# A change to a kernel

A Trainium2 kernel in raw Bass. Each change is traced through the code before it is run; then its result is given, and at the end why.

## The inputs

From the reference program:

~~~python
kernel_name = 'mk_adj_seq_d4_adj_r2_a514d2'
~~~

The reference program's inputs, by name, type and shape:

~~~text
x: float32 [64, 128, 256]
adj: float32 [64, 128, 128]
L0_gnn_Wq: float32 [256, 256]
L0_gnn_bq: float32 [256]
L0_gnn_Wk: float32 [256, 256]
L0_gnn_bk: float32 [256]
L0_gnn_Wv: float32 [256, 256]
L0_gnn_bv: float32 [256]
L0_gnn_Wo: float32 [256, 256]
L0_gnn_bo: float32 [256]
L0_gnn_gamma: float32 [256]
L0_gnn_beta: float32 [256]
L1_gnn_fc_w: float32 [256, 256]
L1_gnn_fc_b: float32 [256]
L1_gnn_q_w: float32 [1, 256]
L1_gnn_q_b: float32 [1]
L1_gnn_k_w: float32 [1, 256]
L1_gnn_k_b: float32 [1]
L2_gnn_W_q: float32 [256, 256]
L2_gnn_b_q: float32 [256]
L2_gnn_W_k: float32 [256, 256]
L2_gnn_b_k: float32 [256]
L2_gnn_W_v: float32 [256, 256]
L2_gnn_b_v: float32 [256]
L2_gnn_w_g: float32 [512]
L2_gnn_b_g: float32 []
L3_gnn_W_fc: float32 [256, 256]
L3_gnn_b_fc: float32 [256]
L3_gnn_w_q: float32 [256, 1]
L3_gnn_b_q: float32 [1]
L3_gnn_w_k: float32 [256, 1]
L3_gnn_b_k: float32 [1]
~~~

## The kernel

This version passes the check below. Parts that the changes do not touch are left out, as marked.

~~~python
from contextlib import ExitStack
import concourse.bass as bass
from concourse import mybir
FP32 = mybir.dt.float32
FP32R = mybir.dt.float32r
BF16 = mybir.dt.bfloat16
ALU = mybir.AluOpType
ACT = mybir.ActivationFunctionType
AX = mybir.AxisListType
B, N, D, H = 64, 128, 256, 8
DK = D // H
P = 128
KT = D // P
HPT = P // DK
HPR = HPT // 2
PAIRS = B // 2
PN = 2 * N
DX = D + 2
LATE = 4
CHUNKS = 8
LN_EPS = 1e-05
ADJ_MIN = 1e-08
ADJ_EPS = 1e-09
MASKED = 1e9
LEAKY = 0.01
W_SLOTS = ["q0", "k0", "v0", "o0", "fc1", "q2", "k2", "v2", "fc3"]
B_SLOTS = ["v0", "o0", "fc1", "v2", "fc3"]
def wait(eng, sem, value):
    if isinstance(value, int) and value <= 0:
        return
    eng.wait_ge(sem, value)
def steps(eng, first, last, even_first, even_end, emit):
    for t in range(first, even_first):
        emit(t, t % 2)
    with eng.Fori(even_first, even_end - 1, 2) as t:
        emit(t, 0)
        emit(t + 1, 1)
    for t in range(even_end, last + 1):
        emit(t, t % 2)
def head(s):
    half, m, r = s // HPT, s % HPT // HPR, s % HPR
    return m * HPT + half * HPR + r
def within(t, lo, hi):
    return not isinstance(t, int) or lo <= t < hi
def build(nc, x, adj, weights, fc_rev, qk_w, bias_cols, bias_rows, qk_b, gamma, beta, w_g, b_g, eye, out):
    ctx = ExitStack()
    with ctx:
        def sb(name, shape, dt=FP32):
            return ctx.enter_context(nc.sbuf_tensor(name, shape, dt))
        def sem(name):
            return ctx.enter_context(nc.semaphore(name))
        X = sb("X", [P, B * D])
        ADJ = sb("ADJ", [P, B * N])
# ... lines 54 to 64 left out
        QT = sb("QT", [P, 2, KT, PN])
        KBD = sb("KBD", [P, 2, KT, 2, HPR, N])
        V = sb("V", [P, 2, 2, H, DK])
        ones32 = sb("ones32", [P, DK])
        negmax = sb("negmax", [P, 2, H])
        adjw = sb("adjw", [P, 2, 2, N])
        node_b = sb("node_b", [P, 2, 2, 2])
        log_adj = sb("log_adj", [P, 2, 2, N])
        edge_b = sb("edge_b", [P, 2, 2, N])
        att = sb("att", [P, 2, H, N])
        attT = sb("attT", [P, 2, H, N])
        asum = sb("asum", [P, 2, H])
        rsum = sb("rsum", [P, 2, H])
        rsumT = sb("rsumT", [P, 2, KT, N])
        oT = sb("oT", [P, KT, PN])
        onorm = sb("onorm", [P, 2, D])
        oT_hi = sb("oT_hi", [P, KT, PN], FP32R)
        oT_lo = sb("oT_lo", [P, KT, PN], FP32R)
# ... lines 83 to 87 left out
        mhalf = sb("mhalf", [P, 1])
        eps_col = sb("eps_col", [P, 1])
        ln_eps = sb("ln_eps", [P, 1])
        spare = att[:, :, :, :].rearrange("p a h n -> p (a h n)")
        VX = spare[:, 0:4 * DX].rearrange("p (a j d) -> p a j d", a=2, j=2)
        mbias, logit, leaky = (spare[:, 4 * DX + n * PN:4 * DX + (n + 1) * PN].rearrange("p (j n) -> p j n", j=2)
                               for n in range(3))
# ... lines 95 to 98 left out
        bank = [ctx.enter_context(nc.psum_tensor(f"bank{n}", [P, 512], FP32)) for n in range(4)]
        SC = ctx.enter_context(nc.psum_tensor("SC", [P, H, N], FP32))
        AT = ctx.enter_context(nc.psum_tensor("AT", [P, H, N], FP32))
        XO, QK, VY, PV = bank
# ... lines 103 to 109 left out
        prepared = sem("prepared")
        stored = sem("stored")
        xfinal = [sem(f"xfinal{l}") for l in range(4)]
        G = B // CHUNKS
# ... lines 114 to 136 left out
        def slot(names, name):
            return names.index(name)
        FC = [slot(W_SLOTS, "fc1"), slot(W_SLOTS, "fc3")]
        WV2 = slot(W_SLOTS, "v2")
        FB = [slot(B_SLOTS, "fc1"), slot(B_SLOTS, "fc3")]
# ... lines 142 to 153 left out
        def scalar_prep(act):
# ... lines 155 to 167 left out
            for s in (0, 2):
                nc.scalar.mul(bcol[:, s, :], bcol[:, s, :], float(DK) ** -0.5).then_inc(prepared, 1)
            act.wait_ge(prepared, PREPARED)
            for c in range(LATE, CHUNKS):
                act.dma_start(Xg[:, G * c:G * (c + 1), :],
                              x[G * c:G * (c + 1)].rearrange("g p d -> p g d")).then_inc(load_x[c], 16)
        def gpsimd_prep(pool):
            nc.gpsimd.memset(KBD[:, :, :, :, :, :], 0.0).then_inc(prepared, 1)
            nc.gpsimd.memset(ones32[:, :], 1.0).then_inc(prepared, 1)
            nc.gpsimd.memset(mhalf[:, :], -0.5).then_inc(prepared, 1)
            nc.gpsimd.memset(eps_col[:, :], ADJ_EPS).then_inc(prepared, 1)
            nc.gpsimd.memset(ln_eps[:, :], LN_EPS).then_inc(prepared, 1)
            nc.gpsimd.memset(row_raw[:, :, D:DX], 0.0).then_inc(prep_p, 1)
            nc.gpsimd.memset(ones3[:, :], 0.0).then_inc(prep_p, 1)
            pool.wait_ge(prep_p, 2)
            for r in (0, 32, 64):
                nc.gpsimd.memset(ones3[r:r + 1, :], 1.0).then_inc(prepared, 1)
        def tensor_prep(pe):
            pe.wait_ge(load_c, 11 * 16)
# ... lines 187 to 240 left out
        PREPARED = 2 + 5 + 3 + 1 + 2 + 1 + 3
# ... lines 242 to 266 left out
        def attention(layer):
            L = f"{layer}"
# ... lines 269 to 275 left out
            k_ready, k_done_a, k_done_v = sem("k_ready" + L), sem("k_done_a" + L), sem("k_done_v" + L)
            v_ready, v_done = sem("v_ready" + L), sem("v_done" + L)
            s_ready, max_done = sem("s_ready" + L), sem("max_done" + L)
            exp_half, mul_half = sem("exp_half" + L), sem("mul_half" + L)
            at_ready, at_done = sem("at_ready" + L), sem("at_done" + L)
            pv_ready, rec_done, norm_done = sem("pv_ready" + L), sem("rec_done" + L), sem("norm_done" + L)
            adj_ready = sem("adj_ready" + L)
# ... lines 283 to 286 left out
            log_done, kb_ready, edge_done = sem("log_done" + L), sem("kb_ready" + L), sem("edge_done" + L)
            sum_done, copied, back_ready = sem("sum_done" + L), sem("copied" + L), sem("back_ready" + L)
            VB = [VY, XO]
            final = xfinal[layer]
            def start(eng):
                if layer:
                    eng.wait_ge(xfinal[layer - 1], B)
                else:
                    eng.wait_ge(prepared, PREPARED)
            progs["sync"].append(lambda sp: (start(sp), stage_x(sp, layer, staged, xt_ready)))
            def split_out(pool, pair):
                wait(pool, ot_hi, pair + 1)
                nc.gpsimd.tensor_tensor(oT_lo[:, :, :], oT[:, :, :], oT_hi[:, :, :].bitcast(FP32),
                                        ALU.subtract).then_inc(ot_lo, 1)
            def add_x(t, par):
                for j in range(2):
                    g = 2 * t + j
                    xg = X[:, bass.ds(g * D, D)]
                    wait(nc.gpsimd, norm_done, g + 1)
                    nc.gpsimd.tensor_tensor(xg, onorm[:, j, :], xg, ALU.add).then_inc(final, 1)
            def pool_step(t, par):
                if within(t, 1, PAIRS + 1):
                    inverse_std(t - 1)
                if within(t, 0, PAIRS):
                    split_out(nc.gpsimd, t)
            def inverse_std(t):
                for j in range(2):
                    g = 2 * t + j
                    wait(nc.gpsimd, mv_done, g + 1)
                    nc.gpsimd.tensor_tensor(veps[:, j, :], mv[:, j, 1:2], ln_eps[:, :], ALU.add)\
                        .then_inc(ve_done, 1)
                    wait(nc.gpsimd, ve_done, g + 1)
                    wait(nc.gpsimd, final, g - 1)
                    nc.gpsimd.tensor_tensor(rstd[:, j, :], veps[:, j, :], mhalf[:, :], ALU.pow)\
                        .then_inc(rstd_done, 1)
            def pool_prog(pool):
                if normed:
                    start(pool)
                    steps(pool, 0, PAIRS, 2, PAIRS, pool_step)
                else:
                    start(pool)
                    steps(pool, 0, PAIRS - 1, 2, PAIRS, add_x)
            progs["gpsimd"].append(pool_prog)
            def transpose_x(pe, i, par):
                pe.wait_ge(staged[par], 8 * (i - par) + 16)
                wait(pe, xt_lo, i)
                if not normed:
                    wait(pe, edge_done, 2 * i)
                for k in range(KT):
                    for j in range(2):
                        mm = nc.tensor.transpose(XO[:, k * PN + j * N:k * PN + (j + 1) * N],
                                                 xin[:, par, j, k * P:(k + 1) * P], ident[:, :])
                mm.then_inc(xt_ready, 1)
            def project_out(pe, pair):
                pe.wait_ge(ot_hi, pair + 1)
                pe.wait_ge(ot_lo, pair + 1)
                wait(pe, v_done, pair + 3 if not isinstance(pair, int) else min(pair + 3, PAIRS))
                wo = slot(W_SLOTS, "o0")
                for j in range(2):
                    o = VY[:, j * D:(j + 1) * D]
                    nc.tensor.matmul(o, ones3[:, :], brow[:, slot(B_SLOTS, "o0"), 0:D], start=True, stop=False)
                    for k in range(KT):
                        mm = matmul3(o, oT_hi[:, k, j * N:(j + 1) * N], oT_lo[:, k, j * N:(j + 1) * N],
                                     w_hi[:, wo, k, 0:D], w_lo[:, wo, k, 0:D], False, k == KT - 1)
                mm.then_inc(y_ready, 1)
            def project_v(pe, t, par):
                if normed:
                    wait(pe, res_done, 2 * (t - 2))
                else:
                    wait(pe, xt_lo, t + 1)
                    wait(pe, edge_done, 2 * t)
                wait(pe, v_done, t)
                for j in range(2):
                    o = VY[:, j * D:(j + 1) * D] if normed else VB[j][:, 0:DX]
                    mm = projected(o, t, j, wv, bv, D if normed else DX, par)
                mm.then_inc(v_ready, 1)
            def spread_keys(pe, t, par):
                pe.wait_ge(v_done, t + 1)
                for j in range(2):
                    mm = nc.tensor.transpose(VB[j][:, 3 * N:4 * N],
                                             node_b[:, par, j, 1:2].broadcast_to([P, P]), ident[:, :])
                mm.then_inc(kb_ready, 1)
            def project_t(o_bank, w, par, ready):
                for m in range(KT):
                    for k in range(KT):
                        mm = matmul3(o_bank[:, m * PN:(m + 1) * PN],
                                     w_hi[:, w, k, m * P:(m + 1) * P], w_lo[:, w, k, m * P:(m + 1) * P],
                                     xT_hi[:, par, k, :], xT_lo[:, par, k, :], k == 0, k == KT - 1)
                mm.then_inc(ready, 1)
            def scores(pe, g, j, par):
                if normed:
                    wait(pe, exp_half, 2 * g)
                else:
                    wait(pe, sum_done, g)
                for m in range(KT):
                    for half in range(2):
                        rows = slice(half * HPR * DK, (half + 1) * HPR * DK)
                        at = half * HPT + m * HPR
                        mm = nc.tensor.matmul(SC[:, at:at + HPR, :].rearrange("p h n -> p (h n)"),
                                              QT[rows, par, m, j * N:(j + 1) * N],
                                              KBD[rows, par, m, j, :, :].rearrange("p h n -> p (h n)"),
                                              start=True, stop=True)
                mm.then_inc(s_ready, 1)
            def transpose_att(pe, g, j):
                wait(pe, mul_half if normed else exp_half, 2 * g + 2)
                wait(pe, at_done, g)
                for h in range(H):
                    mm = nc.tensor.transpose(AT[:, h, :], att[:, j, h, :], ident[:, :])
                mm.then_inc(at_ready, 1)
            def values(pe, g, j, par):
                wait(pe, at_done, g + 1)
                wait(pe, norm_done, g)
                for s in range(H):
                    m, r = head(s) // HPT, head(s) % HPT
                    rows = slice(r * DK, (r + 1) * DK)
                    mm = nc.tensor.matmul(PV[rows, m * N:(m + 1) * N], V[:, par, j, head(s), :],
                                          attT[:, j, s, :], start=True, stop=True)
                    if normed:
                        mm = nc.tensor.matmul(PV[rows, D + m * N:D + (m + 1) * N], ones32[:, :],
                                              attT[:, j, s, :], start=True, stop=True)
                mm.then_inc(pv_ready, 1)
            def transpose_back(pe, g, j):
                wait(pe, copied, g + 1)
                for m in range(KT):
                    mm = nc.tensor.transpose(PV[:, D + m * P:D + (m + 1) * P], oT[:, m, j * N:(j + 1) * N],
                                             ident[:, :])
                mm.then_inc(back_ready, 1)
            def pe_step(t, par):
# ... lines 415 to 428 left out
                    wait(pe, k_done_a, t)
                    wait(pe, k_done_v, t)
                    project_t(QK, wq, par, q_ready)
                if not normed and last:
                    transpose_back(pe, bp - 1, 0)
                if last:
                    transpose_att(pe, bp, 1)
                if normed and more:
                    transpose_x(pe, t + 1, 1 - par)
                if proj:
                    project_v(pe, t, par)
                    if not normed:
                        pe.wait_ge(q_done, t + 1)
                        project_t(QK, wk, par, k_ready)
                if last:
                    pe.wait_ge(v_done, t - 1)
                    values(pe, bp, 1, par)
                if here:
                    scores(pe, b, 1, 1 - par)
                if not normed and last:
                    transpose_back(pe, bp, 1)
                if proj:
                    if normed:
                        pe.wait_ge(q_done, t + 1)
                        project_t(QK, wk, par, k_ready)
                    else:
                        spread_keys(pe, t, par)
                if here:
                    transpose_att(pe, a, 0)
                if not normed and more:
                    transpose_x(pe, t + 1, 1 - par)
                if normed and last:
                    project_out(pe, t - 2)
                if here:
                    pe.wait_ge(v_done, t)
                    values(pe, a, 0, 1 - par)
            def pe_prog(pe):
                start(pe)
                transpose_x(pe, 0, 0)
                steps(pe, 0, PAIRS + 1, 4, PAIRS - 2, pe_step)
            progs["tensor"].append(pe_prog)
            def exps(act, g, j, hf):
                if hf == 0:
                    act.wait_ge(max_done, g + 1)
                    wait(act, at_ready, g - 1)
                    if not normed:
                        wait(act, rec_done, g - 1)
                for s in range(hf * HPT, (hf + 1) * HPT):
                    if normed:
                        ins = nc.scalar.activation(att[:, j, s, :], SC[:, s, :], ACT.Exp,
                                                   bias=negmax[:, j, s:s + 1])
                    else:
                        h = head(s)
                        ins = nc.scalar.activation(att[:, j, s, :], att[:, j, s, :], ACT.Exp,
                                                   bias=negmax[:, j, s:s + 1], accum_out=asum[:, j, h:h + 1])
                ins.then_inc(exp_half, 1)
            def evac_att(act, g, j):
                act.wait_ge(at_ready, g + 1)
                wait(act, pv_ready, g - 1)
                nc.scalar.copy(attT[:, j, :, :], AT[:, :, :]).then_inc(at_done, 1)
            def evac_x(act, i, par):
                act.wait_ge(xt_ready, i + 1)
                wait(act, k_ready, i - 1)
                wait(act, v_ready, i - 1)
                nc.scalar.copy(xT_hi[:, par, :, :], XO[:, :].rearrange("p (k n) -> p k n", k=KT))\
                    .then_inc(xt_hi, 1)
            def evac_q(act, t, par):
                act.wait_ge(q_ready, t + 1)
                wait(act, s_ready, 2 * (t - 1))
                for m in range(KT):
                    ins = nc.scalar.activation(QT[:, par, m, :], QK[:, m * PN:(m + 1) * PN], ACT.Identity,
                                               bias=bcol[:, cq, m:m + 1], scale=float(DK) ** -0.5)
                ins.then_inc(q_done, 1)
            def evac_k(act, t, par):
                act.wait_ge(k_ready, t + 1)
                wait(act, s_ready, 2 * (t - 1))
                for m in range(KT):
                    for r in range(2):
                        q = slice(r * DK, (r + 1) * DK)
                        ins = nc.scalar.activation(
                            KBD[q, par, m, :, r % HPR, :], QK[q, m * PN:(m + 1) * PN].rearrange("p (j n) -> p j n", j=2),
                            ACT.Identity, bias=bcol[q, ck, m:m + 1])
                ins.then_inc(k_done_a, 1)
            def evac_v(act, t, par):
                act.wait_ge(v_ready, t + 1)
                wait(act, pv_ready, 2 * (t - 1))
                if normed:
                    nc.scalar.copy(V[:, par, :, :, 0:DK],
                                   VY[:, :].rearrange("p (j h d) -> p j h d", j=2, h=H)).then_inc(v_done, 1)
                    return
                wait(act, edge_done, 2 * (t - 1))
                for j in range(2):
                    nc.scalar.copy(V[:, par, j, :, 0:DK], VB[j][:, 0:D].rearrange("p (h d) -> p h d", h=H))
                    ins = nc.scalar.copy(node_b[:, par, j, :], VB[j][:, D:DX])
                ins.then_inc(v_done, 1)
            def log_edges(act, t, par):
                wait(act, edge_done, 2 * (t - 1))
                nc.scalar.activation(log_adj[:, par, :, :].rearrange("p j n -> p (j n)"),
                                     ADJ[:, bass.ds(t * PN, PN)], ACT.Ln, bias=eps_col[:, :])\
                    .then_inc(log_done, 1)
            def high_out(act, pair):
                wait(act, norm_done, 2 * pair + 2)
                wait(act, y_ready, pair)
                nc.scalar.copy(oT_hi[:, :, :], oT[:, :, :]).then_inc(ot_hi, 1)
            def act_step(t, par):
                act = nc.scalar
                a, b, bp = 2 * (t - 1), 2 * (t - 1) + 1, 2 * (t - 1) - 1
                proj = within(t, 0, PAIRS)
                here = within(t, 1, PAIRS + 1)
                last = within(t, 2, PAIRS + 2)
                more = within(t, -1, PAIRS - 1)
                if normed:
                    if here:
                        exps(act, a, 0, 0)
                    if last:
                        evac_att(act, bp, 1)
                    if here:
                        exps(act, a, 0, 1)
                    if more:
                        evac_x(act, t + 1, 1 - par)
                    if proj:
                        evac_q(act, t, par)
                        evac_v(act, t, par)
                    if last:
                        high_out(act, t - 2)
                    if here:
                        exps(act, b, 1, 0)
                        exps(act, b, 1, 1)
                        evac_att(act, a, 0)
                    if proj:
                        evac_k(act, t, par)
                else:
                    if proj:
                        evac_q(act, t, par)
# ... lines 563 to 581 left out
                evac_x(act, 0, 0)
                steps(act, 0, PAIRS + 1, 4, PAIRS - 2, act_step)
            progs["scalar"].append(act_prog)
            def add_edges(dve, g, j, epar):
                dve.wait_ge(s_ready, g + 1)
                dve.wait_ge(edge_done, g + 1)
                wait(dve, at_ready, g - 1)
                nc.vector.tensor_tensor(att[:, j, :, :], SC[:, :, :],
                                        edge_b[:, epar, j, :].unsqueeze(1).broadcast_to([P, H, N]),
                                        ALU.add).then_inc(sum_done, 1)
            def head_max(dve, g, j):
                wait(dve, exp_half, 2 * (g - 1))
                if normed:
                    dve.wait_ge(s_ready, g + 1)
                    src = SC[:, :, :]
                else:
                    dve.wait_ge(sum_done, g + 1)
                    src = att[:, j, :, :]
                nc.vector.tensor_reduce(negmax[:, j, :], src, AX.X, ALU.max, negate=True)\
                    .then_inc(max_done, 1)
            def edge_bias(dve, t, par):
                dve.wait_ge(kb_ready, t + 1)
                dve.wait_ge(log_done, t + 1)
                wait(dve, sum_done, 2 * (t - 1))
                for j in range(2):
                    nc.vector.scalar_tensor_tensor(edge_b[:, par, j, :], VB[j][:, 3 * N:4 * N],
                                                   node_b[:, par, j, 0:1], log_adj[:, par, j, :],
                                                   ALU.add, ALU.add).then_inc(edge_done, 1)
            def clip_adj(dve, t, par):
                wait(dve, mul_half, 4 * (t - 1))
                nc.vector.tensor_scalar(adjw[:, par, :, :].rearrange("p j n -> p (j n)"),
                                        ADJ[:, bass.ds(t * PN, PN)], ADJ_MIN, None, ALU.max)\
                    .then_inc(adj_ready, 1)
            def weigh(dve, g, j, t, par, hf):
                if hf == 0:
                    dve.wait_ge(adj_ready, t)
                dve.wait_ge(exp_half, 2 * g + 1 + hf)
                part = att[:, j, hf * HPT:(hf + 1) * HPT, :]
                nc.vector.tensor_tensor(part, part, adjw[:, par, j, :].unsqueeze(1).broadcast_to([P, HPT, N]),
                                        ALU.mult).then_inc(mul_half, 1)
            def normalise(dve, g, j, pair):
                dve.wait_ge(pv_ready, g + 1)
                half = [PV[:, n * D:(n + 1) * D].rearrange("p (m n) -> p m n", m=KT) for n in range(2)]
                nc.vector.reciprocal(rsumT[:, j, :, :], half[1]).then_inc(rec_done, 1)
                dve.wait_ge(rec_done, g + 1)
                wait(dve, ot_lo, pair)
                nc.vector.tensor_tensor(oT[:, :, j * N:(j + 1) * N], half[0], rsumT[:, j, :, :],
                                        ALU.mult).then_inc(norm_done, 1)
            def reciprocals(dve, g, j):
                wait(dve, norm_done, g - 1)
                wait(dve, exp_half, 2 * g + 2)
                nc.vector.reciprocal(rsum[:, j, :], asum[:, j, :]).then_inc(rec_done, 1)
            def copy_out(dve, g, j):
                dve.wait_ge(pv_ready, g + 1)
                wait(dve, back_ready, g - 1)
                nc.vector.tensor_copy(oT[:, :, j * N:(j + 1) * N],
                                      PV[:, 0:D].rearrange("p (m n) -> p m n", m=KT)).then_inc(copied, 1)
            def finish(dve, g, j):
                wait(dve, back_ready, g + 1)
                wait(dve, rec_done, g + 1)
                wait(dve, final, g - 1)
                nc.vector.tensor_tensor(onorm[:, j, :].rearrange("p (h d) -> p h d", h=H),
                                        PV[:, D:2 * D].rearrange("p (h d) -> p h d", h=H),
                                        rsum[:, j, :].unsqueeze(2).broadcast_to([P, H, DK]),
                                        ALU.mult).then_inc(norm_done, 1)
            def low_x(dve, i, par):
                dve.wait_ge(xt_hi, i + 1)
                nc.vector.tensor_tensor(xT_lo[:, par, :, :], XO[:, :].rearrange("p (k n) -> p k n", k=KT),
                                        xT_hi[:, par, :, :].bitcast(FP32), ALU.subtract).then_inc(xt_lo, 1)
            def residual(dve, pair):
                dve.wait_ge(y_ready, pair + 1)
                for j in range(2):
                    g = 2 * pair + j
                    wait(dve, final, g - 1)
                    nc.vector.tensor_tensor(yres[:, j, :], VY[:, j * D:(j + 1) * D],
                                            X[:, bass.ds(g * D, D)], ALU.add).then_inc(res_done, 1)
            def moments(dve, pair):
                for j in range(2):
                    g = 2 * pair + j
                    dve.wait_ge(res_done, g + 1)
                    nc.vector.bn_stats(stats[:, j, :], yres[:, j, :]).then_inc(st_done, 1)
            def aggregate_waits(dve, pair):
                dve.wait_ge(st_done, 2 * pair + 2)
                wait(dve, z_done, 2 * pair)
                wait(dve, ve_done, 2 * pair)
            def aggregate(dve, pair):
                for j in range(2):
                    nc.vector.bn_aggr(mv[:, j, :], stats[:, j, :]).then_inc(mv_done, 1)
            def center(dve, pair):
                for j in range(2):
                    g = 2 * pair + j
                    dve.wait_ge(mv_done, g + 1)
                    nc.vector.scalar_tensor_tensor(yres[:, j, :], yres[:, j, :], mv[:, j, 0:1], gamma_b[:, :],
                                                   ALU.subtract, ALU.mult).then_inc(z_done, 1)
            def scale_shift(dve, pair):
                for j in range(2):
                    g = 2 * pair + j
                    dve.wait_ge(z_done, g + 1)
                    dve.wait_ge(rstd_done, g + 1)
                    nc.vector.scalar_tensor_tensor(X[:, bass.ds(g * D, D)], yres[:, j, :], rstd[:, j, :],
                                                   beta_b[:, :], ALU.mult, ALU.add).then_inc(final, 1)
            def evac_k_dve(dve, t, par):
                dve.wait_ge(k_ready, t + 1)
                wait(dve, s_ready, 2 * (t - 1))
                for m in range(KT):
                    for r in range(2, HPT):
                        q = slice(r * DK, (r + 1) * DK)
                        ins = nc.vector.tensor_scalar(
                            KBD[q, par, m, :, r % HPR, :], QK[q, m * PN:(m + 1) * PN].rearrange("p (j n) -> p j n", j=2),
                            bcol[q, ck, m:m + 1], None, ALU.add)
                ins.then_inc(k_done_v, 1)
            def dve_step(t, par):
                dve = nc.vector
# ... lines 695 to 697 left out
                last = within(t, 2, PAIRS + 2)
                older = within(t, 3, PAIRS + 3)
                more = within(t, -1, PAIRS - 1)
                if here and not normed:
                    add_edges(dve, a, 0, 1 - par)
                if here:
                    head_max(dve, a, 0)
                if normed:
                    if older:
                        moments(dve, t - 3)
                        aggregate_waits(dve, t - 3)
                    if here:
                        weigh(dve, a, 0, t, 1 - par, 0)
                    if older:
                        aggregate(dve, t - 3)
                        center(dve, t - 3)
                    if here:
                        weigh(dve, a, 0, t, 1 - par, 1)
                    if more:
                        low_x(dve, t + 1, 1 - par)
                    if older:
                        scale_shift(dve, t - 3)
                    if proj:
                        clip_adj(dve, t, par)
                    if last:
                        normalise(dve, bp, 1, t - 2)
                    if here:
                        head_max(dve, b, 1)
                    if here:
                        weigh(dve, b, 1, t, 1 - par, 0)
                    if proj:
                        evac_k_dve(dve, t, par)
                    if here:
                        weigh(dve, b, 1, t, 1 - par, 1)
                    if last:
                        residual(dve, t - 2)
                    if here:
                        normalise(dve, a, 0, t - 1)
                else:
                    if last:
                        finish(dve, bp - 1, 0)
# ... lines 739 to 742 left out
                    if last:
                        copy_out(dve, bp, 1)
                    if here:
                        add_edges(dve, b, 1, 1 - par)
                    if last:
                        finish(dve, bp, 1)
                    if proj:
# ... lines 750 to 765 left out
        def masked_layer(layer):
            L = f"{layer}"
# ... lines 768 to 776 left out
            VB = [[QK[:, :], VY[:, :]], [SC[:, HPT:, :].rearrange("p h n -> p (h n)"), AT[:, HPT:, :].rearrange("p h n -> p (h n)")]]
            KB = SC[:, 0:2, :]
            PT = AT[:, 0:2, :]
            def start(eng):
                eng.wait_ge(xfinal[layer - 1], B)
            progs["sync"].append(lambda sp: (start(sp), stage_x(sp, layer, staged, xt_ready)))
            def transpose_x(pe, i, par):
                pe.wait_ge(staged[par], 8 * (i - par) + 16)
                wait(pe, xt_lo, i)
                for k in range(KT):
                    for j in range(2):
                        mm = nc.tensor.transpose(XO[:, k * PN + j * N:k * PN + (j + 1) * N],
                                                 xin[:, par, j, k * P:(k + 1) * P], ident[:, :])
                mm.then_inc(xt_ready, 1)
# ... lines 791 to 821 left out
            def pe_prog(pe):
                start(pe)
                transpose_x(pe, 0, 0)
                steps(pe, 0, PAIRS + 1, 4, PAIRS - 2, pe_step)
            progs["tensor"].append(pe_prog)
            def evac_x(act, i, par):
                act.wait_ge(xt_ready, i + 1)
                wait(act, v_ready, i - 1)
                nc.scalar.copy(xT_hi[:, par, :, :], XO[:, :].rearrange("p (k n) -> p k n", k=KT))\
                    .then_inc(xt_hi, 1)
# ... lines 832 to 857 left out
            def low_x(dve, i, par):
                dve.wait_ge(xt_hi, i + 1)
                nc.vector.tensor_tensor(xT_lo[:, par, :, :], XO[:, :].rearrange("p (k n) -> p k n", k=KT),
                                        xT_hi[:, par, :, :].bitcast(FP32), ALU.subtract).then_inc(xt_lo, 1)
# ... lines 862 to 935 left out
def kernel(**inputs):
# ... lines 937 to 948 left out
    rows = [a[n] for n in ("L0_gnn_bv", "L0_gnn_bo", "L1_gnn_fc_b", "L2_gnn_b_v", "L3_gnn_b_fc")]
# ... lines 950 to 964 left out
    args = [nc.dram_tensor(k, v.shape, mybir.dt.from_np(v.dtype), kind="ExternalInput").ap()
            for k, v in arrays.items()]
    out = nc.dram_tensor("out", [B, N, D], FP32, kind="ExternalOutput").ap()
# ... lines 968 to 971 left out
~~~

## The check

Each version is built for the chip and then run in the instruction-level simulator with its race detector on. The run must end, and the outputs must be finite and agree with the reference within bounds. A version can fail by a data race, a semaphore race, a deadlock, NaN or inf, wrong values, a read of memory that it has not written, or a refusal by the build. The simulator fills memory that was never written with NaN and refuses most reads of bytes that still belong to an earlier tile.

## Change 1, to the kernel above

~~~diff
--- before.py
+++ after.py
@@ -40,6 +40,8 @@
 def head(s):
     half, m, r = s // HPT, s % HPT // HPR, s % HPR
     return m * HPT + half * HPR + r
+def place(h):
+    return [head(s) for s in range(H)].index(h)
 def within(t, lo, hi):
     return not isinstance(t, int) or lo <= t < hi
 def build(nc, x, adj, weights, fc_rev, qk_w, bias_cols, bias_rows, qk_b, gamma, beta, w_g, b_g, eye, out):
@@ -65,9 +67,7 @@
         QT = sb("QT", [P, 2, KT, PN])
         KBD = sb("KBD", [P, 2, KT, 2, HPR, N])
         V = sb("V", [P, 2, 2, H, DK])
-        ones32 = sb("ones32", [P, DK])
         negmax = sb("negmax", [P, 2, H])
-        adjw = sb("adjw", [P, 2, 2, N])
         node_b = sb("node_b", [P, 2, 2, 2])
         log_adj = sb("log_adj", [P, 2, 2, N])
         edge_b = sb("edge_b", [P, 2, 2, N])
@@ -75,7 +75,6 @@
         attT = sb("attT", [P, 2, H, N])
         asum = sb("asum", [P, 2, H])
         rsum = sb("rsum", [P, 2, H])
-        rsumT = sb("rsumT", [P, 2, KT, N])
         oT = sb("oT", [P, KT, PN])
         onorm = sb("onorm", [P, 2, D])
         oT_hi = sb("oT_hi", [P, KT, PN], FP32R)
@@ -88,6 +87,7 @@
         mhalf = sb("mhalf", [P, 1])
         eps_col = sb("eps_col", [P, 1])
         ln_eps = sb("ln_eps", [P, 1])
+        zero_col = sb("zero_col", [P, 1])
         spare = att[:, :, :, :].rearrange("p a h n -> p (a h n)")
         VX = spare[:, 0:4 * DX].rearrange("p (a j d) -> p a j d", a=2, j=2)
         mbias, logit, leaky = (spare[:, 4 * DX + n * PN:4 * DX + (n + 1) * PN].rearrange("p (j n) -> p j n", j=2)
@@ -173,7 +173,7 @@
                               x[G * c:G * (c + 1)].rearrange("g p d -> p g d")).then_inc(load_x[c], 16)
         def gpsimd_prep(pool):
             nc.gpsimd.memset(KBD[:, :, :, :, :, :], 0.0).then_inc(prepared, 1)
-            nc.gpsimd.memset(ones32[:, :], 1.0).then_inc(prepared, 1)
+            nc.gpsimd.memset(zero_col[:, :], 0.0).then_inc(prepared, 1)
             nc.gpsimd.memset(mhalf[:, :], -0.5).then_inc(prepared, 1)
             nc.gpsimd.memset(eps_col[:, :], ADJ_EPS).then_inc(prepared, 1)
             nc.gpsimd.memset(ln_eps[:, :], LN_EPS).then_inc(prepared, 1)
@@ -276,7 +276,7 @@
             k_ready, k_done_a, k_done_v = sem("k_ready" + L), sem("k_done_a" + L), sem("k_done_v" + L)
             v_ready, v_done = sem("v_ready" + L), sem("v_done" + L)
             s_ready, max_done = sem("s_ready" + L), sem("max_done" + L)
-            exp_half, mul_half = sem("exp_half" + L), sem("mul_half" + L)
+            exp_half, scale_half = sem("exp_half" + L), sem("scale_half" + L)
             at_ready, at_done = sem("at_ready" + L), sem("at_done" + L)
             pv_ready, rec_done, norm_done = sem("pv_ready" + L), sem("rec_done" + L), sem("norm_done" + L)
             adj_ready = sem("adj_ready" + L)
@@ -294,10 +294,12 @@
                 else:
                     eng.wait_ge(prepared, PREPARED)
             progs["sync"].append(lambda sp: (start(sp), stage_x(sp, layer, staged, xt_ready)))
-            def split_out(pool, pair):
-                wait(pool, ot_hi, pair + 1)
-                nc.gpsimd.tensor_tensor(oT_lo[:, :, :], oT[:, :, :], oT_hi[:, :, :].bitcast(FP32),
-                                        ALU.subtract).then_inc(ot_lo, 1)
+            def scale(g, j, hf):
+                wait(nc.gpsimd, rec_done, 2 * g + 1 + hf)
+                part = slice(hf * HPT, (hf + 1) * HPT)
+                nc.gpsimd.tensor_tensor(att[:, j, part, :], att[:, j, part, :],
+                                        rsum[:, j, part].unsqueeze(2).broadcast_to([P, HPT, N]),
+                                        ALU.mult).then_inc(scale_half, 1)
             def add_x(t, par):
                 for j in range(2):
                     g = 2 * t + j
@@ -305,10 +307,12 @@
                     wait(nc.gpsimd, norm_done, g + 1)
                     nc.gpsimd.tensor_tensor(xg, onorm[:, j, :], xg, ALU.add).then_inc(final, 1)
             def pool_step(t, par):
+                if within(t, 3, PAIRS + 3):
+                    inverse_std(t - 3)
                 if within(t, 1, PAIRS + 1):
-                    inverse_std(t - 1)
-                if within(t, 0, PAIRS):
-                    split_out(nc.gpsimd, t)
+                    for j in range(2):
+                        for hf in range(2):
+                            scale(2 * (t - 1) + j, j, hf)
             def inverse_std(t):
                 for j in range(2):
                     g = 2 * t + j
@@ -322,7 +326,7 @@
             def pool_prog(pool):
                 if normed:
                     start(pool)
-                    steps(pool, 0, PAIRS, 2, PAIRS, pool_step)
+                    steps(pool, 1, PAIRS + 2, 4, PAIRS - 2, pool_step)
                 else:
                     start(pool)
                     steps(pool, 0, PAIRS - 1, 2, PAIRS, add_x)
@@ -338,8 +342,8 @@
                                                  xin[:, par, j, k * P:(k + 1) * P], ident[:, :])
                 mm.then_inc(xt_ready, 1)
             def project_out(pe, pair):
-                pe.wait_ge(ot_hi, pair + 1)
-                pe.wait_ge(ot_lo, pair + 1)
+                pe.wait_ge(ot_hi, 2 * pair + 2)
+                pe.wait_ge(ot_lo, 2 * pair + 2)
                 wait(pe, v_done, pair + 3 if not isinstance(pair, int) else min(pair + 3, PAIRS))
                 wo = slot(W_SLOTS, "o0")
                 for j in range(2):
@@ -374,10 +378,7 @@
                                      xT_hi[:, par, k, :], xT_lo[:, par, k, :], k == 0, k == KT - 1)
                 mm.then_inc(ready, 1)
             def scores(pe, g, j, par):
-                if normed:
-                    wait(pe, exp_half, 2 * g)
-                else:
-                    wait(pe, sum_done, g)
+                wait(pe, sum_done, g)
                 for m in range(KT):
                     for half in range(2):
                         rows = slice(half * HPR * DK, (half + 1) * HPR * DK)
@@ -388,22 +389,18 @@
                                               start=True, stop=True)
                 mm.then_inc(s_ready, 1)
             def transpose_att(pe, g, j):
-                wait(pe, mul_half if normed else exp_half, 2 * g + 2)
+                wait(pe, scale_half if normed else exp_half, 2 * g + 2)
                 wait(pe, at_done, g)
                 for h in range(H):
                     mm = nc.tensor.transpose(AT[:, h, :], att[:, j, h, :], ident[:, :])
                 mm.then_inc(at_ready, 1)
             def values(pe, g, j, par):
                 wait(pe, at_done, g + 1)
-                wait(pe, norm_done, g)
-                for s in range(H):
-                    m, r = head(s) // HPT, head(s) % HPT
-                    rows = slice(r * DK, (r + 1) * DK)
-                    mm = nc.tensor.matmul(PV[rows, m * N:(m + 1) * N], V[:, par, j, head(s), :],
-                                          attT[:, j, s, :], start=True, stop=True)
-                    if normed:
-                        mm = nc.tensor.matmul(PV[rows, D + m * N:D + (m + 1) * N], ones32[:, :],
-                                              attT[:, j, s, :], start=True, stop=True)
+                wait(pe, ot_lo if normed else norm_done, g)
+                for h in range(H):
+                    m, r = h // HPT, h % HPT
+                    mm = nc.tensor.matmul(PV[r * DK:(r + 1) * DK, m * N:(m + 1) * N], V[:, par, j, h, :],
+                                          attT[:, j, place(h), :], start=True, stop=True)
                 mm.then_inc(pv_ready, 1)
             def transpose_back(pe, g, j):
                 wait(pe, copied, g + 1)
@@ -429,39 +426,52 @@
                     wait(pe, k_done_a, t)
                     wait(pe, k_done_v, t)
                     project_t(QK, wq, par, q_ready)
-                if not normed and last:
-                    transpose_back(pe, bp - 1, 0)
-                if last:
-                    transpose_att(pe, bp, 1)
-                if normed and more:
-                    transpose_x(pe, t + 1, 1 - par)
-                if proj:
-                    project_v(pe, t, par)
-                    if not normed:
+                if normed:
+                    if proj:
+                        project_v(pe, t, par)
+                    if more:
+                        transpose_x(pe, t + 1, 1 - par)
+                    if last:
+                        transpose_att(pe, bp, 1)
+                    if here:
+                        scores(pe, b, 1, 1 - par)
+                    if last:
+                        pe.wait_ge(v_done, t - 1)
+                        values(pe, bp, 1, par)
+                    if proj:
                         pe.wait_ge(q_done, t + 1)
                         project_t(QK, wk, par, k_ready)
-                if last:
-                    pe.wait_ge(v_done, t - 1)
-                    values(pe, bp, 1, par)
-                if here:
-                    scores(pe, b, 1, 1 - par)
-                if not normed and last:
-                    transpose_back(pe, bp, 1)
-                if proj:
-                    if normed:
+                    if here:
+                        transpose_att(pe, a, 0)
+                    if last:
+                        project_out(pe, t - 2)
+                    if here:
+                        pe.wait_ge(v_done, t)
+                        values(pe, a, 0, 1 - par)
+                else:
+                    if last:
+                        transpose_back(pe, bp - 1, 0)
+                        transpose_att(pe, bp, 1)
+                    if proj:
+                        project_v(pe, t, par)
                         pe.wait_ge(q_done, t + 1)
                         project_t(QK, wk, par, k_ready)
-                    else:
+                    if last:
+                        pe.wait_ge(v_done, t - 1)
+                        values(pe, bp, 1, par)
+                    if here:
+                        scores(pe, b, 1, 1 - par)
+                    if last:
+                        transpose_back(pe, bp, 1)
+                    if proj:
                         spread_keys(pe, t, par)
-                if here:
-                    transpose_att(pe, a, 0)
-                if not normed and more:
-                    transpose_x(pe, t + 1, 1 - par)
-                if normed and last:
-                    project_out(pe, t - 2)
-                if here:
-                    pe.wait_ge(v_done, t)
-                    values(pe, a, 0, 1 - par)
+                    if here:
+                        transpose_att(pe, a, 0)
+                    if more:
+                        transpose_x(pe, t + 1, 1 - par)
+                    if here:
+                        pe.wait_ge(v_done, t)
+                        values(pe, a, 0, 1 - par)
             def pe_prog(pe):
                 start(pe)
                 transpose_x(pe, 0, 0)
@@ -471,16 +481,11 @@
                 if hf == 0:
                     act.wait_ge(max_done, g + 1)
                     wait(act, at_ready, g - 1)
-                    if not normed:
-                        wait(act, rec_done, g - 1)
+                    wait(act, rec_done, 2 * (g - 1) if normed else g - 1)
                 for s in range(hf * HPT, (hf + 1) * HPT):
-                    if normed:
-                        ins = nc.scalar.activation(att[:, j, s, :], SC[:, s, :], ACT.Exp,
-                                                   bias=negmax[:, j, s:s + 1])
-                    else:
-                        h = head(s)
-                        ins = nc.scalar.activation(att[:, j, s, :], att[:, j, s, :], ACT.Exp,
-                                                   bias=negmax[:, j, s:s + 1], accum_out=asum[:, j, h:h + 1])
+                    at = s if normed else head(s)
+                    ins = nc.scalar.activation(att[:, j, s, :], att[:, j, s, :], ACT.Exp,
+                                               bias=negmax[:, j, s:s + 1], accum_out=asum[:, j, at:at + 1])
                 ins.then_inc(exp_half, 1)
             def evac_att(act, g, j):
                 act.wait_ge(at_ready, g + 1)
@@ -522,14 +527,21 @@
                     ins = nc.scalar.copy(node_b[:, par, j, :], VB[j][:, D:DX])
                 ins.then_inc(v_done, 1)
             def log_edges(act, t, par):
+                if normed:
+                    act.wait_ge(adj_ready, t + 1)
+                    wait(act, sum_done, 2 * (t - 1))
+                    nc.scalar.activation(edge_b[:, par, :, :], log_adj[:, par, :, :], ACT.Ln, bias=zero_col[:, :])\
+                        .then_inc(log_done, 1)
+                    return
                 wait(act, edge_done, 2 * (t - 1))
                 nc.scalar.activation(log_adj[:, par, :, :].rearrange("p j n -> p (j n)"),
                                      ADJ[:, bass.ds(t * PN, PN)], ACT.Ln, bias=eps_col[:, :])\
                     .then_inc(log_done, 1)
-            def high_out(act, pair):
-                wait(act, norm_done, 2 * pair + 2)
+            def high_out(act, pair, j):
+                act.wait_ge(pv_ready, 2 * pair + j + 1)
                 wait(act, y_ready, pair)
-                nc.scalar.copy(oT_hi[:, :, :], oT[:, :, :]).then_inc(ot_hi, 1)
+                nc.scalar.copy(oT_hi[:, :, j * N:(j + 1) * N], PV[:, 0:D].rearrange("p (m n) -> p m n", m=KT))\
+                    .then_inc(ot_hi, 1)
             def act_step(t, par):
                 act = nc.scalar
                 a, b, bp = 2 * (t - 1), 2 * (t - 1) + 1, 2 * (t - 1) - 1
@@ -538,25 +550,29 @@
                 last = within(t, 2, PAIRS + 2)
                 more = within(t, -1, PAIRS - 1)
                 if normed:
+                    if last:
+                        high_out(act, t - 2, 0)
+                    if proj:
+                        evac_q(act, t, par)
                     if here:
                         exps(act, a, 0, 0)
-                    if last:
-                        evac_att(act, bp, 1)
-                    if here:
                         exps(act, a, 0, 1)
+                    if proj:
+                        evac_v(act, t, par)
                     if more:
                         evac_x(act, t + 1, 1 - par)
-                    if proj:
-                        evac_q(act, t, par)
-                        evac_v(act, t, par)
-                    if last:
-                        high_out(act, t - 2)
+                    if last:
+                        evac_att(act, bp, 1)
+                    if proj:
+                        log_edges(act, t, par)
+                    if last:
+                        high_out(act, t - 2, 1)
+                    if proj:
+                        evac_k(act, t, par)
                     if here:
                         exps(act, b, 1, 0)
+                        evac_att(act, a, 0)
                         exps(act, b, 1, 1)
-                        evac_att(act, a, 0)
-                    if proj:
-                        evac_k(act, t, par)
                 else:
                     if proj:
                         evac_q(act, t, par)
@@ -582,22 +598,20 @@
                 evac_x(act, 0, 0)
                 steps(act, 0, PAIRS + 1, 4, PAIRS - 2, act_step)
             progs["scalar"].append(act_prog)
-            def add_edges(dve, g, j, epar):
+            def add_edges(dve, g, j, pair, epar):
                 dve.wait_ge(s_ready, g + 1)
-                dve.wait_ge(edge_done, g + 1)
+                if normed:
+                    dve.wait_ge(log_done, pair + 1)
+                else:
+                    dve.wait_ge(edge_done, g + 1)
                 wait(dve, at_ready, g - 1)
                 nc.vector.tensor_tensor(att[:, j, :, :], SC[:, :, :],
                                         edge_b[:, epar, j, :].unsqueeze(1).broadcast_to([P, H, N]),
                                         ALU.add).then_inc(sum_done, 1)
             def head_max(dve, g, j):
                 wait(dve, exp_half, 2 * (g - 1))
-                if normed:
-                    dve.wait_ge(s_ready, g + 1)
-                    src = SC[:, :, :]
-                else:
-                    dve.wait_ge(sum_done, g + 1)
-                    src = att[:, j, :, :]
-                nc.vector.tensor_reduce(negmax[:, j, :], src, AX.X, ALU.max, negate=True)\
+                dve.wait_ge(sum_done, g + 1)
+                nc.vector.tensor_reduce(negmax[:, j, :], att[:, j, :, :], AX.X, ALU.max, negate=True)\
                     .then_inc(max_done, 1)
             def edge_bias(dve, t, par):
                 dve.wait_ge(kb_ready, t + 1)
@@ -608,29 +622,25 @@
                                                    node_b[:, par, j, 0:1], log_adj[:, par, j, :],
                                                    ALU.add, ALU.add).then_inc(edge_done, 1)
             def clip_adj(dve, t, par):
-                wait(dve, mul_half, 4 * (t - 1))
-                nc.vector.tensor_scalar(adjw[:, par, :, :].rearrange("p j n -> p (j n)"),
+                wait(dve, log_done, t - 1)
+                nc.vector.tensor_scalar(log_adj[:, par, :, :].rearrange("p j n -> p (j n)"),
                                         ADJ[:, bass.ds(t * PN, PN)], ADJ_MIN, None, ALU.max)\
                     .then_inc(adj_ready, 1)
-            def weigh(dve, g, j, t, par, hf):
-                if hf == 0:
-                    dve.wait_ge(adj_ready, t)
-                dve.wait_ge(exp_half, 2 * g + 1 + hf)
-                part = att[:, j, hf * HPT:(hf + 1) * HPT, :]
-                nc.vector.tensor_tensor(part, part, adjw[:, par, j, :].unsqueeze(1).broadcast_to([P, HPT, N]),
-                                        ALU.mult).then_inc(mul_half, 1)
-            def normalise(dve, g, j, pair):
-                dve.wait_ge(pv_ready, g + 1)
-                half = [PV[:, n * D:(n + 1) * D].rearrange("p (m n) -> p m n", m=KT) for n in range(2)]
-                nc.vector.reciprocal(rsumT[:, j, :, :], half[1]).then_inc(rec_done, 1)
-                dve.wait_ge(rec_done, g + 1)
-                wait(dve, ot_lo, pair)
-                nc.vector.tensor_tensor(oT[:, :, j * N:(j + 1) * N], half[0], rsumT[:, j, :, :],
-                                        ALU.mult).then_inc(norm_done, 1)
-            def reciprocals(dve, g, j):
-                wait(dve, norm_done, g - 1)
-                wait(dve, exp_half, 2 * g + 2)
-                nc.vector.reciprocal(rsum[:, j, :], asum[:, j, :]).then_inc(rec_done, 1)
+            def reciprocals(dve, g, j, hf=0):
+                if normed:
+                    wait(dve, scale_half, 2 * (g - 1))
+                    dve.wait_ge(exp_half, 2 * g + 1 + hf)
+                    part = slice(hf * HPT, (hf + 1) * HPT)
+                else:
+                    wait(dve, norm_done, g - 1)
+                    dve.wait_ge(exp_half, 2 * g + 2)
+                    part = slice(0, H)
+                nc.vector.reciprocal(rsum[:, j, part], asum[:, j, part]).then_inc(rec_done, 1)
+            def low_out(dve, pair, j):
+                dve.wait_ge(ot_hi, 2 * pair + j + 1)
+                nc.vector.tensor_tensor(oT_lo[:, :, j * N:(j + 1) * N], PV[:, 0:D].rearrange("p (m n) -> p m n", m=KT),
+                                        oT_hi[:, :, j * N:(j + 1) * N].bitcast(FP32),
+                                        ALU.subtract).then_inc(ot_lo, 1)
             def copy_out(dve, g, j):
                 dve.wait_ge(pv_ready, g + 1)
                 wait(dve, back_ready, g - 1)
@@ -698,41 +708,42 @@
                 last = within(t, 2, PAIRS + 2)
                 older = within(t, 3, PAIRS + 3)
                 more = within(t, -1, PAIRS - 1)
-                if here and not normed:
-                    add_edges(dve, a, 0, 1 - par)
+                if normed and last:
+                    low_out(dve, t - 2, 0)
                 if here:
+                    add_edges(dve, a, 0, t - 1, 1 - par)
                     head_max(dve, a, 0)
                 if normed:
                     if older:
                         moments(dve, t - 3)
                         aggregate_waits(dve, t - 3)
-                    if here:
-                        weigh(dve, a, 0, t, 1 - par, 0)
+                    if proj:
+                        clip_adj(dve, t, par)
                     if older:
                         aggregate(dve, t - 3)
                         center(dve, t - 3)
                     if here:
-                        weigh(dve, a, 0, t, 1 - par, 1)
+                        reciprocals(dve, a, 0, 0)
                     if more:
                         low_x(dve, t + 1, 1 - par)
+                    if here:
+                        reciprocals(dve, a, 0, 1)
                     if older:
                         scale_shift(dve, t - 3)
-                    if proj:
-                        clip_adj(dve, t, par)
-                    if last:
-                        normalise(dve, bp, 1, t - 2)
+                    if here:
+                        add_edges(dve, b, 1, t - 1, 1 - par)
+                    if last:
+                        low_out(dve, t - 2, 1)
                     if here:
                         head_max(dve, b, 1)
-                    if here:
-                        weigh(dve, b, 1, t, 1 - par, 0)
                     if proj:
                         evac_k_dve(dve, t, par)
                     if here:
-                        weigh(dve, b, 1, t, 1 - par, 1)
+                        reciprocals(dve, b, 1, 0)
                     if last:
                         residual(dve, t - 2)
                     if here:
-                        normalise(dve, a, 0, t - 1)
+                        reciprocals(dve, b, 1, 1)
                 else:
                     if last:
                         finish(dve, bp - 1, 0)
@@ -743,7 +754,7 @@
                     if last:
                         copy_out(dve, bp, 1)
                     if here:
-                        add_edges(dve, b, 1, 1 - par)
+                        add_edges(dve, b, 1, t - 1, 1 - par)
                     if last:
                         finish(dve, bp, 1)
                     if proj:
~~~

### Trace

1. Hunks in order.
- `place(h)`: inverse of `head`, a Python index.
- Buffers: `ones32`, `adjw`, `rsumT` go; `zero_col` [P,1] comes, and its memset takes the place of the `ones32` memset on `prepared`.
- Semaphores: `mul_half` becomes `scale_half`.
- Pool: `split_out` goes; `scale` multiplies `att` by `rsum`; `inverse_std` moves to t-3; the `steps` range becomes 1..PAIRS+2.
- PE: `project_out` waits for 2·pair+2; `scores` always waits on `sum_done`; `transpose_att` waits on `scale_half`; `values` loses the `ones32` matmuls and waits on `ot_lo`; the normed step order is rewritten.
- ACT: `exps` works in place on `att` with `accum_out`; `log_edges` gets a normed branch; `high_out` reads PV per j; the normed step order is rewritten.
- DVE: `add_edges` and `head_max` serve both forms; `clip_adj` writes `log_adj`; `weigh` and `normalise` go; `reciprocals` works by halves; `low_out` comes; the order is rewritten.

2. `zero_col`: who writes it before `log_edges` reads it? `nc.gpsimd.memset(zero_col[:, :], 0.0).then_inc(prepared, 1)`. One memset replaces one, so `PREPARED` (17) still adds up, and `start` waits for it in layer 0. The normed layer is layer 0, since it uses slots q0 and o0. Closed.

3. Index order in `values`. With HPT=4, HPR=2, `head(s)` for s=0..7 gives 0,1,4,5,2,3,6,7. `place(2)`=4 and `head(4)`=2. V column h and `attT` position `place(h)` therefore match. `asum` is written at s, `reciprocals` takes halves of s, and `scale` uses the same halves. Consistent.

4. Arithmetic. `add_edges` adds ln(max(adj, 1e-8)) to the scores, so exp yields exp(score)·adj up to a row factor, and `accum_out` gives the row sum over keys. Scaling by `rsum` before the transpose equals the old division after PV. No difference in meaning.

5. `log_adj` and `edge_b` slots. `clip_adj(t)` waits `log_done` ≥ t-1, so the reader of pair t-2 has finished. `log_edges(t)` waits `adj_ready` ≥ t+1 and `sum_done` ≥ 2(t-1), so both `add_edges` of pair t-2 have finished. For t=2 these are 1, then 3 and 2. Ordered.

6. `att`, `asum`, `rsum`. `add_edges(g)` waits `at_ready` ≥ g-1, meaning the transpose of g-2 is over, and that waited on `scale_half`. `exps(g)` waits `rec_done` ≥ 2(g-1), both halves of g-2. `reciprocals` waits `scale_half` ≥ 2(g-1) before reusing `rsum[j]`. `scale` touches only SBUF, which suits GpSimd. These hold.

7. PV. `high_out` waits `pv_ready` ≥ g+1, `low_out` waits `ot_hi` ≥ g+1, and `values(g)` waits `ot_lo` ≥ g. The ACT read, the DVE read and the next PE write form a chain, so the bank collision that the Trainium skill describes for PSUM (two engines in one bank × quadrant) is excluded here. `oT_hi` reuse is held by `y_ready` ≥ pair.

8. Do the rewritten orders still meet their waits? Trip t=0: ACT emits `evac_q(0)`, `evac_v(0)` (`pv_ready` ≥ -2, skipped), `evac_x(1)`, `log_edges(0)`, `evac_k(0)`. PE gives `project_v(0)`, `transpose_x(1)`, then the key projection. DVE gives `clip_adj(0)` before `low_x(1)`. Each wait is met by something issued ahead of it.

9. Trip t=1, a=0, b=1. ACT: `evac_q(1)`, both `exps(0)`, `evac_v(1)` (`pv_ready` ≥ 0, skipped), `evac_x(2)`, `log_edges(1)`, `evac_k(1)`, `exps(1,·,0)`, `evac_att(0)`, `exps(1,·,1)`. `last` is false, so there is no `evac_att(bp)`. `evac_att(0)` needs `transpose_att(0)`, which needs `scale_half` ≥ 2, which needs the two reciprocals of g=0. DVE issues those before anything that waits on the late ACT work. PE ends with `values(0)`. At the end of this trip `at_done` is 1 and `pv_ready` reaches 1.

10. Trip t=2, a=2, b=3, bp=1. The new ACT order is `high_out(0,0)`, `evac_q(2)`, `exps(2)` twice, then `evac_v(act, t, par)`, `evac_x`, and only then `evac_att(act, bp, 1)`. `high_out(0,0)` needs `pv_ready` ≥ 1, which is met. `exps(2)` needs `add_edges(2)`, whose `at_ready` ≥ 1 is met.

11. Is `evac_v(2)` satisfiable there? Its unchanged lines are `act.wait_ge(v_ready, t + 1)` and `wait(act, pv_ready, 2 * (t - 1))`. The second asks `pv_ready` ≥ 2. The first two increments come from `values(0)` and `values(1)`. `values(1)` is `values(pe, bp, 1, par)` in PE step 2, and begins with `wait(pe, at_done, g + 1)`, that is `at_done` ≥ 2.

12. Who gives the second `at_done`? Only `evac_att` increments it. `evac_att(0)` gave the first in step 1; `evac_att(1)` is the `evac_att(act, bp, 1)` that stands behind `evac_v(2)` on the same queue. The Trainium skill's PSUM page states that the ScalarE queue is strict FIFO, so it cannot pass the blocked instruction. PE meanwhile may complete `project_v(2)` and `transpose_att(1)`, but stops at `values(1)`. ACT waits for PE and PE waits for ACT.

13. Could omitted lines break the cycle? The normed branch of `act_step` is printed whole in the diff, and the omitted tail follows the non-normed branch. The omitted part of `pe_step` precedes the query projection; `values` of bp is issued in the printed part. The old order had `evac_att(bp)` ahead of `evac_v(t)`, so the same wait was then satisfiable. A middle trip t=10 repeats it: `pv_ready` ≥ 18 needs `values(17)`, which needs `at_done` ≥ 18 from `evac_att(17)`, queued later. It never gets that far.

14. Remaining places, briefly. `inverse_std(t-3)` on the Pool first runs at t=3, beyond the stop. `project_out(0)` at t=2 stands behind `values(1)` on PE and is never reached. No race or unwritten read was found in trips 0 and 1.

15. Weighing. The cycle between `evac_v(2)` and `values(1)` depends on no timing and is met in the third trip of layer 0, before any output is stored. No earlier fault appeared in the places traced. The forecast is a deadlock.

Verdict before the run: it deadlocks (chance of passing: 2 in 100).

### Result

The version deadlocked.

~~~text
DeadlockException: Deadlock detected!
simulate(): machine quiescent with 18 timeline(s) still parked — deadlock:
  core 0 I-1962: parked on SemWait { wait: SyncWait { sync_type: semaphore, id: 144, ant_name: Some("at_done0"), wait_mode: sem_ge_imm, wait_value: Some(2), wait_reg: None }, receive_overhead_ns: 12 }
  core 0 I-313: parked on SemWait { wait: SyncWait { sync_type: semaphore, id: 146, ant_name: Some("rec_done0"), wait_mode: sem_ge_imm, wait_value: Some(6), wait_reg: None }, receive_overhead_ns: 35 }
  core 0 I-4481: parked on SemWait { wait: SyncWait { sync_type: semaphore, id: 130, ant_name: Some("xt_hi0"), wait_mode: sem_ge_imm, wait_value: Some(4), wait_reg: None }, receive_overhead_ns: 7 }
[cut]
~~~

## Trying a fix

Steps 11 and 12 found it. I-1962's `at_done0` ≥ 2 is `values(1)`; I-4481's `xt_hi0` ≥ 4 is `low_x(3)`, and I-313's `rec_done0` ≥ 6 is `scale(2, 0, 1)`, both downstream. The printed message is cut. `evac_att(bp)` must precede `evac_v(t)` on ACT.

~~~diff
--- before.py
+++ after.py
@@ -558,6 +558,4 @@
                         exps(act, a, 0, 0)
                         exps(act, a, 0, 1)
-                    if proj:
-                        evac_v(act, t, par)
                     if more:
                         evac_x(act, t + 1, 1 - par)
@@ -565,4 +563,5 @@
                         evac_att(act, bp, 1)
                     if proj:
+                        evac_v(act, t, par)
                         log_edges(act, t, par)
                     if last:
~~~

ACT now issues `evac_att(bp)` before `evac_v(t)`, so `values(bp)` gets its `at_done` and then supplies `pv_ready` ≥ 2(t-1). Its other waits hold: `scores(b)` needs only `add_edges(a)`, and `ot_lo` comes from `low_out(t-2, 0)`. `project_out(t-2)` still finds `v_done` ≥ t+1 later. No wait or buffer changes. The risk is a second fault beyond trip 2, where nothing has run yet; the printed waits from there on appear satisfiable, so a pass is likely. Chance of passing: 83 in 100.

The patched version passed the check.

The pass confirms the cause, and the patch cures the deadlock; the patched version was not run on a chip. No wait is added or loosened. The patch gives up the change's early place for `evac_v`, so `VY` is read later in the ACT order. One detail of the forecast is off: `project_out` asks for `min(pair + 3, PAIRS)`, so in trips 32 and 33 it is 32, not t+1. The printed code shows no second place to mend.

## Why change 1 failed

A wait on an in-order queue is safe only if nothing that its producer needs stands behind it on that queue. The code's semaphore counts give the dependence, and the PSUM page's strict FIFO for ScalarE keeps `evac_att` from passing. Before the change, `evac_att(act, bp, 1)` stood ahead of `evac_v`, and that order was the protection. A chip would hang too, by the same rule (not run).

The trace in hindsight. The trace's forecast of a deadlock was right, and steps 10 to 12 decided it. The first run settles that trips 0 and 1 get through and that no left-out line breaks the cycle, which step 13 argued only from the printed parts, placing the left-out tail of `act_step` in the non-normed branch by inference. Step 8 rested in part on left-out lines of `pe_step`, where the query projection's guard stands. The pass of the patched version is consistent with steps 2 to 7 in the simulator, and shows that the other rewritten orders can also be met past trip 2, where step 14 stopped looking.

To carry over. When a software-pipelined step is reordered on a FIFO engine, for each wait that changed places with another instruction take the first trip in which it is not skipped and follow the awaited count to its producer. Check that nothing the producer needs, directly or through other queues, is queued behind that wait on the same engine.
